# Recurrence, S4D convolution, gated scan and routed expert MLPs in one kernel

A Trainium2 kernel in Tile, and a series of changes to it. Each change is traced through the code, then its result is given.

The kernel runs a chunked recurrence, an S4D convolution, a gated scan with a shared MLP, and then 16 routed experts one after another. In `_experts` the rows of an expert are gathered ahead by the Pool queue, transposed on TensorE by `to_channels` into the split pair `xh` and `xl`, and multiplied through `gate_up` and `down`. The `gate_up` of an expert's first 256 columns runs outside any branch, while a `side` callback transposes the rows of the next expert; the rest runs inside a `tc.Switch` whose arm `z` finishes blocks 0 to `z` (for the last expert, block 0 is finished ahead of it). Pool `xe` holds two experts' pairs, `gp` holds the gathered rows from expert 2 on, and `fg` holds the rows of experts 0 and 1 and the staged weights. Tile derives the semaphores from the tile accesses, and `InOrder` adds same-engine ordering edges.

## The inputs

The reference program's inputs, by name, type and shape:

~~~text
x: float32 [8, 512, 256]
cond_1024: float32 [8, 256]
L0_cond_Wx: float32 [256, 256]
L0_cond_Wh: float32 [256, 256]
L0_cond_b: float32 [256]
L0_attn_A_log: float32 [64]
L0_attn_D: float32 [256]
L0_attn_C_re: float32 [256, 64]
L0_attn_C_im: float32 [256, 64]
L0_attn_log_dt: float32 [256]
L0_cond2_W_f: float32 [256, 256]
L0_cond2_b_f: float32 [256]
L0_cond2_W_i: float32 [256, 256]
L0_cond2_b_i: float32 [256]
L0_cond2_W_h: float32 [256, 256]
L0_cond2_b_h: float32 [256]
L0_ffn_router_w: float32 [256, 16]
L0_ffn_router_b: float32 [16]
L0_ffn_w_gate: float32 [16, 256, 352]
L0_ffn_w_up: float32 [16, 256, 352]
L0_ffn_w_down: float32 [16, 352, 256]
L0_ffn_sw_gate: float32 [256, 352]
L0_ffn_sw_up: float32 [256, 352]
L0_ffn_sw_down: float32 [352, 256]
~~~

## The kernel

This version passes the check below. Parts that the changes do not touch are left out, as marked.

~~~python
import numpy as np
from contextlib import ExitStack
import concourse.bass as bass
import concourse.tile as tile
from concourse import mybir
from concourse.masks import make_identity
F32 = mybir.dt.float32
F32R = mybir.dt.float32r
F16 = mybir.dt.float16
I32 = mybir.dt.int32
U32 = mybir.dt.uint32
AF = mybir.ActivationFunctionType
ALU = mybir.AluOpType
AX = mybir.AxisListType
PSUM = bass.MemoryType.PSUM
DRAM = bass.MemoryType.DRAM
B, T, D = 8, 512, 256
C, L, W, NCHEAP = 16, 32, 40, 20
NS = 64
CL = 64
GP = 16
NG = 128 // GP
E, F, CAP = 16, 352, 640
CARRY_TOL = 2e-6
WARM = 16
def body(tc, A, out, dbg=None):
    nc = tc.nc
    dbg = dbg or {}
    with ExitStack() as es:
        const = es.enter_context(tc.tile_pool(name="const", bufs=1))
        dram = es.enter_context(tc.tile_pool(name="dram", bufs=1, space=DRAM))
        ident = const.tile([128, 128], F32, name="ident")
        make_identity(nc, ident)
        idh = const.tile([128, 128], F16, name="idh")
        nc.vector.tensor_copy(idh, ident)
        h0T = const.tile([128, 2, B], F32, name="h0T")
        slab = es.enter_context(tc.tile_pool(name="slab", bufs=1))
# ... lines 38 to 45 left out
def carry_differs(nc, pool, pt, ident, s0, end):
    df = pool.tile([128, 2, 120], F32, tag="df", name="df", bufs=1)
    nc.vector.tensor_tensor(df, s0[:, :, 8:128], end[:, :, 0:120], ALU.subtract)
    mx = pool.tile([128, 1], F32, tag="mx", name="mx", bufs=1)
    nc.vector.tensor_reduce(mx, df.rearrange("p k n -> p (k n)"), AX.X, ALU.max, apply_absolute_value=True)
    p = pt.tile([128, 512], F32, tag="pt", name="p")
    nc.tensor.transpose(p[0:1, 0:128], mx, ident)
    m1 = pool.tile([1, 1], F32, tag="m1", name="m1", bufs=1)
    nc.vector.tensor_reduce(m1, p[0:1, 0:128], AX.X, ALU.max)
    flag = pool.tile([1, 1], I32, tag="flag", name="flag", bufs=1)
    nc.vector.tensor_scalar(flag, m1, CARRY_TOL, None, ALU.is_gt)
    return flag
def stage_rnn_conv(tc, A, es, ident, idh, h0T, slab, dram, dbg):
    nc = tc.nc
    xp = es.enter_context(tc.tile_pool(name="xp", bufs=1))
    x32 = xp.tile([128, 2, L, 128], F32, name="x32")
    tabs = es.enter_context(tc.tile_pool(name="tabs", bufs=1))
    tw = es.enter_context(tc.tile_pool(name="tw", bufs=1))
    cst = es.enter_context(tc.tile_pool(name="cst", bufs=1))
    pt = es.enter_context(tc.tile_pool(name="pt", bufs=1, space=PSUM))
    NB = 3
    tab = [tabs.tile([128, 6, 2, GP * NS], F16, name=f"tab{i}") for i in range(NB)]
    xw = slab.tile([128, L, 2, 2, 128], F16, tag="A", name="xw")
    H = slab.tile([128, 2, T, 2, B], F16, tag="B", name="H")
    NA = W - L
    order = list(range(L - NA, L)) + list(range(0, L - NA))
    S = 256.0
    with ExitStack() as r:
        wk = r.enter_context(tc.tile_pool(name="wk", bufs=2))
        wp = r.enter_context(tc.tile_pool(name="wp", bufs=1))
        pr = r.enter_context(tc.tile_pool(name="pr", bufs=2, space=PSUM))
        pw = r.enter_context(tc.tile_pool(name="pw", bufs=3, space=PSUM))
# ... lines 78 to 82 left out
        wz = tw.tile([128, 256], F16, tag="t2", name="wz")
        nc.vector.memset(wz, 0.0)
        pz = pt.tile([128, 512], F32, tag="pt", name="pz")
        for _ in range(WARM):
            nc.tensor.matmul(pz[:, 0:256], wz[:, 0:128], wz, start=True, stop=True)
        def weight(nm, q, tag):
            w = tw.tile([128, 2, 256], F32, tag=tag, name="w")
            q.dma_start(w, A[nm].rearrange("(k p) n -> p k n", p=128))
            hi = wp.tile([128, 2, 256], F16, name="hi" + nm)
            lo = wp.tile([128, 2, 256], F16, name="lo" + nm)
            nc.vector.tensor_scalar(hi, w, S, None, ALU.mult)
            nc.vector.scalar_tensor_tensor(lo, w, S, hi, ALU.mult, ALU.subtract)
            return hi, lo
        wxh, wxl = weight("L0_cond_Wx", nc.scalar, "t1")
        bias = wp.tile([128, 2], F32, name="bias")
# ... lines 98 to 100 left out
        s0 = wp.tile([128, 2, 128], F32, name="s0")
        end = wp.tile([128, 2, 128], F32, name="end")
        def xprep():
            for g in range(L // 4):
                t0 = order[g * 4]
                xh = wk.tile([128, 2, 512], F16, tag="xh", name="xh")
                xl = wk.tile([128, 2, 512], F16, tag="xl", name="xl")
# ... lines 108 to 112 left out
                for m in range(2):
                    p = pw.tile([128, 512], F32, tag="pw", name="pw")
# ... lines 115 to 122 left out
        def state(full):
            st = []
            for z in range(2):
                hs = wk.tile([128, 2, 2, 64], F16, tag=f"hs{z}", name="hs")
                st.append((hs[:, 0], hs[:, 1], wk.tile([128, 2, 64], F32, tag=f"hf{z}", name="hf", bufs=1) if full else None))
            return st
        def state_H(t):
            st = []
            for z in range(2):
                hl = []
                for q in range(2):
                    o = H[:, q, L - 1 - t, :, :]
                    hl.append(bass.AP(tensor=o.tensor, offset=o.offset + (C - 1 - z * 8) * L * 16,
                                      ap=[list(o.ap[0]), [8, 2], [-16 * L, 8], [1, 8]]))
                st.append((hl[0], hl[1], wk.tile([128, 2, 64], F32, tag=f"hf{z}", name="hf", bufs=1)))
            return st
        pmm = InOrder(tc, nc.tensor.matmul)
        def lanes(v, lo):
            return v[:, :, lo:64] if len(v.shape) == 3 else v
        def step(tau, coff, hin, cheap, dst, keep=None):
            for z in range(2):
                lo, n = max(coff - z * 64, 0), 64 - max(coff - z * 64, 0)
                x0 = z * 64 + lo - coff
                ps = pr.tile([128, 2, 64], F32, tag=f"pr{z}", name="ps")
# ... lines 147 to 155 left out
                if hf is not None:
                    hv = keep[:, :, z * 64 + lo:z * 64 + 64] if keep is not None else hf[:, :, lo:64]
                    nc.scalar.activation(hv, ps[:, :, lo:64], AF.Tanh, scale=1 / S)
                    nc.vector.tensor_tensor(lanes(low, lo), like(hv), lanes(hi, lo), ALU.subtract)
        def main_phase(side=None):
            st = state(False)
            for z in range(2):
                src = s0[:, :, z * 64:(z + 1) * 64]
                nc.vector.tensor_copy(st[z][0], src)
                nc.vector.tensor_tensor(st[z][1], src, st[z][0], ALU.subtract)
            for t in range(L):
                nx = state_H(t)
                step(t, 0, st, False, nx, end if t == L - 1 else None)
                st = nx
                if side is not None:
                    side(t)
# ... lines 172 to 210 left out
    U = slab.tile([128, 128, 2, 64], F16, tag="A", name="U")
    with ExitStack() as r:
        pu = r.enter_context(tc.tile_pool(name="pu", bufs=4, space=PSUM))
        n = 0
        for b in range(B):
            for hl in range(2):
                pp = pu.tile([128, 8, 128], F16, tag="pu", name="pp")
# ... lines 218 to 226 left out
    Y = U.rearrange("p q l n -> p q (l n)").bitcast(F32)
    with ExitStack() as r:
        pg = r.enter_context(tc.tile_pool(name="pg", bufs=2, space=PSUM))
        py = r.enter_context(tc.tile_pool(name="py", bufs=2, space=PSUM))
        cw = r.enter_context(tc.tile_pool(name="cw", bufs=2))
        tw2 = r.enter_context(tc.tile_pool(name="tw2", bufs=1))
        t3 = slab.tile([128, 6, 2, GP * NS], F16, tag="B", name="t3")
# ... lines 234 to 240 left out
        for g in range(NG * 2):
# ... lines 242 to 245 left out
            G = pg.tile([128, 8, 64], F32, tag="pg", name="G")
            Yp = py.tile([128, 8, 8, 8], F32, tag="py", name="Yp")
# ... lines 248 to 250 left out
            dm = cw.tile([128, 8, 8, 8], F32, tag="dm", name="dm")
            nc.gpsimd.tensor_tensor(dm, dec[:, g * 8:g * 8 + 8].unsqueeze(2).unsqueeze(3).broadcast_to([128, 8, 8, 8]),
                                    mask.unsqueeze(1).unsqueeze(1).broadcast_to([128, 8, 8, 8]), ALU.mult)
            S_ = cw.tile([128, 8, 8, 8], F32, tag="S", name="S")
            nc.vector.tensor_tensor_scan(fl(S_), fl(dm), G.rearrange("p q n -> p (q n)"), 0.0, ALU.mult, ALU.add)
            R = cw.tile([128, 2, 8, 8, 7], F16, tag="R", name="R")
# ... lines 257 to 272 left out
        x1 = slab.tile([128, 2, B, T], F32, tag="B", name="x1")
        px = r.enter_context(tc.tile_pool(name="px", bufs=3, space=PSUM))
        xv = x32.rearrange("p k t (c r b) -> p k b c r t", r=2, b=B)
        for b in range(B):
            for c4 in range(2):
                p = px.tile([128, 4, 2, 64], F32, tag="px", name="p")
# ... lines 279 to 286 left out
def s4d_tables(tc, A, cst, pt, ident, tab, dram):
    nc = tc.nc
    dtp = cst.tile([128, 128], F32, name="dtp")
    dtrow = cst.tile([128, 128], F32, name="dtrow")
    arow = cst.tile([128, NS], F32, name="arow")
    acol = cst.tile([128, 1], F32, name="acol")
    ct = cst.tile([128, 128], F32, name="ct")
    dcol = cst.tile([128, 2], F32, name="dcol")
# ... lines 295 to 306 left out
    dec = cst.tile([128, 128], F32, name="dec")
    nc.scalar.activation(dec, dta, AF.Exp, scale=-float(CL))
    tcol = cst.tile([128, NS], F32, name="tcol")
    nc.gpsimd.iota(tcol, [[1, NS]], base=1, channel_multiplier=0, allow_small_or_imprecise_dtypes=True)
    ri = cst.tile([128, 1], I32, name="ri")
    nc.gpsimd.iota(ri, [[0, 1]], base=0, channel_multiplier=1)
    nc.vector.tensor_scalar(ri, ri, 1, None, ALU.arith_shift_right)
    scol = cst.tile([128, 1], F32, name="scol")
    nc.vector.tensor_copy(scol, ri)
    nc.vector.tensor_scalar(scol, scol, -1.0, None, ALU.mult)
    ones2 = cst.tile([128, 2], F16, name="ones2")
# ... lines 318 to 320 left out
    mask = cst.tile([128, 8], F32, name="mask")
# ... lines 322 to 325 left out
    k0 = cst.tile([128, 2], F32, name="k0")
    one2 = cst.tile([128, 2], F32, name="one2")
    nc.vector.tensor_copy(one2, ones2)
    p = pt.tile([128, 512], F32, tag="pt", name="p")
    nc.tensor.matmul(p[:, 0:2], ct, one2, start=True, stop=True)
    nc.vector.tensor_tensor(k0, p[:, 0:2], dcol, ALU.add)
    k0hl = cst.tile([128, 2, 2], F16, name="k0hl")
    nc.vector.tensor_copy(k0hl[:, 0, :], k0)
    nc.vector.tensor_tensor(k0hl[:, 1, :], k0, k0hl[:, 0, :], ALU.subtract)
    KR = 2 * CL + 1
    kd = dram.tile([NG, 2, 2, KR, GP], F16, name="kd")
# ... lines 337 to 340 left out
    def table_values(g, tw, early):
        f2 = lambda v: v.rearrange("p a b -> p (a b)")
        sub = nc.gpsimd.tensor_tensor if early else nc.vector.tensor_tensor
        cp = nc.vector.tensor_copy if early else nc.scalar.copy
        hl = tw.tile([128, 4, GP * NS], F16, tag="hl", name="hl")
        h4 = hl.rearrange("p a (n q) -> p a n q", q=GP)
        for z in range(2):
            ps = slice(g * GP + z * 8, g * GP + z * 8 + 8)
            bp = lambda v: v[:, ps].unsqueeze(1).broadcast_to([128, NS, 8])
            bn = lambda v: v.unsqueeze(2).broadcast_to([128, NS, 8])
            ph, pl, qh, ql = (h4[:, a, :, z * 8:z * 8 + 8] for a in range(4))
            t2 = tw.tile([128, NS, 8], F32, tag="t2", name="t2")
# ... lines 353 to 355 left out
            cp(qh, t2)
            sub(ql, t2, qh, ALU.subtract)
        pk = pt.tile([128, GP, 2], F32, tag="pt", name="pk")
        qv = hl.rearrange("p a (t q) -> p a q t", q=GP)
# ... lines 360 to 362 left out
        kh = tw.tile([CL, 2, 2, GP], F16, tag="kh", name="kh")
        pkv = pk[0:CL].rearrange("p q h -> p h q")
        nc.vector.tensor_copy(kh[:, :, 0, :], pkv)
        nc.vector.tensor_tensor(kh[:, :, 1, :], pkv, kh[:, :, 0, :], ALU.subtract)
        nc.sync.dma_start(kd[g, :, :, CL + 1:KR, :].rearrange("h l t q -> t (h l) q"), kh.rearrange("p h l q -> p (h l) q"))
        for z in range(2):
            ps = slice(g * GP + z * 8, g * GP + z * 8 + 8)
            ph, pl = (h4[:, a, :, z * 8:z * 8 + 8] for a in range(2))
            t1 = tw.tile([128, NS, 8], F32, tag="t1", name="t1")
# ... lines 372 to 374 left out
            cp(ph, t1)
            sub(pl, t1, ph, ALU.subtract)
        return hl
    def place(g, hl, dst):
        for h in range(2):
            nc.sync.dma_start(dst[h::2, 0:2, h, :], hl[h::2, 0:2])
            nc.sync.dma_start(dst[h * 64:(h + 1) * 64, 2:4, h, :], hl[h * 64:(h + 1) * 64, 2:4])
            sl = kd[g, h, 0].rearrange("t q -> (t q)")[0:CL * GP]
            ap = bass.AP(tensor=sl.tensor, offset=sl.offset + GP, ap=[[GP, 64], [KR * GP, 2], [1, CL * GP]])
            nc.sync.dma_start(dst[h::2, 4:6, h, :], ap)
    return table_values, place, dec, mask
class InOrder:
    def __init__(self, tc, fn, last=None):
        self.tc, self.fn, self.last = tc, fn, last if last is not None else []
    @classmethod
    def joined(cls, other, fn):
        return cls(other.tc, fn, other.last)
    def __call__(self, *args, **kw):
        ins = self.fn(*args, **kw)
        if self.last:
            self.tc.add_manual_dep(ins.ins, self.last.pop().ins.name, mybir.DependencyInfo(mybir.DependencyClass.NoSync, mybir.DependencyReason.DATA),
                                   reason="table sets of ScalarE in turn")
        self.last.append(ins)
        return ins
def split_r(copy, tt, hi, lo, src):
    copy(hi, src)
    tt(lo, src, hi.bitcast(F32), ALU.subtract)
def stage_mlp(nc, fg, wg, wu, wd):
    r = [fg.tile([128, 2, F], F32, tag=tag, name="r") for tag in "fg"] + [fg.tile([128, 3, 256], F32, tag="f", name="r")]
    for t, w in zip(r, (wg, wu)):
        nc.sync.dma_start(t, w.rearrange("(k p) f -> p k f", p=128))
    nc.sync.dma_start(r[2][:, 0:2, :], wd[0:256, :].rearrange("(k p) d -> p k d", p=128))
    nc.sync.dma_start(r[2][0:96, 2, :], wd[256:352, :])
    return r
def weight_tiles(wsp):
    return ([wsp.tile([128, 2, 2, F], F32R, tag=t, name=t) for t in ("gh", "gl")]
            + [wsp.tile([128, 3, 256], F32R, tag=t, name=t) for t in ("dh", "dl")])
def split_mlp(r, W, copy, tt):
    gh, gl, dh, dl = W
    for gu in range(2):
        for k in range(2):
            split_r(copy, tt, gh[:, k, gu], gl[:, k, gu], r[gu][:, k])
            yield
    for n, k in ((128, slice(0, 2)), (96, slice(2, 3))):
        split_r(copy, tt, dh[:n, k], dl[:n, k], r[2][:n, k])
        yield
def prep_mlp(nc, fg, wsp, wg, wu, wd):
    W = weight_tiles(wsp)
    for _ in split_mlp(stage_mlp(nc, fg, wg, wu, wd), W, nc.scalar.copy, nc.vector.tensor_tensor):
        pass
    return W
FCH = ((0, 128), (128, 128), (256, 96))
def gate_up(nc, pgu, wk, W, xh, xl, n, acth, actl, o0, q, tags, side=None):
    gh, gl = W[0], W[1]
    for j, (f0, fw) in enumerate(FCH):
        pq = []
        for gu in range(2):
            p = pgu.tile([128, 512], F32, tag=tags[gu], name="p")
            c = 0
            for k in range(2):
                for (w, x) in ((gh, xh), (gl, xh), (gh, xl)):
                    q.mm(p[:fw, :n], w[:, k, gu, f0:f0 + fw], x[:, k, :], start=(c == 0), stop=(c == 5))
                    c += 1
            pq.append(p)
        sg = wk.tile([128, 512], F32, tag="sg", name="sg")
        q.act(sg[:fw, :n], pq[0][:fw, :n], AF.Silu)
        ac = sg
        q.tt(ac[:fw, :n], sg[:fw, :n], pq[1][:fw, :n], ALU.mult)
        q.copy(acth[:fw, j, o0:o0 + n], ac[:fw, :n])
        q.tt(actl[:fw, j, o0:o0 + n], ac[:fw, :n], acth[:fw, j, o0:o0 + n].bitcast(F32), ALU.subtract)
        if side:
            side(j)
class Free:
    def __init__(self, nc, act=None):
        self.mm, self.tp = nc.tensor.matmul, nc.tensor.transpose
        self.act, self.copy, self.tt = act or nc.scalar.activation, nc.scalar.copy, nc.vector.tensor_tensor
class Queues:
    def __init__(self, tc):
        nc = tc.nc
        self.mm = InOrder(tc, nc.tensor.matmul)
        self.tp = InOrder.joined(self.mm, nc.tensor.transpose)
        self.act = InOrder(tc, nc.scalar.activation)
        self.copy = InOrder.joined(self.act, nc.scalar.copy)
        self.tt = InOrder(tc, nc.vector.tensor_tensor)
        self.pool = InOrder(tc, nc.gpsimd.indirect_dma_start)
def down(mm, p, W, acth, actl, o0, stop):
    dh, dl = W[2], W[3]
    c = 0
    for j, (f0, fw) in enumerate(FCH):
        for (a, w) in ((acth, dh), (acth, dl), (actl, dh)):
            mm(p, a[:fw, j, o0:o0 + 128], w[:fw, j, :], start=(c == 0), stop=(stop and c == 8))
            c += 1
NT = B * T // 128
TRASH = B * T
def stage_ffn(tc, A, es, ident, h0T, x1, slab, dram, out, dbg):
    nc = tc.nc
    wsp = es.enter_context(tc.tile_pool(name="wsp", bufs=1))
    fg = es.enter_context(tc.tile_pool(name="fg", bufs=4))
    cs = es.enter_context(tc.tile_pool(name="cs2", bufs=1))
    hidT = slab.tile([128, 2, B, T], F32, tag="A", name="hidT")
    hidd = dram.tile([TRASH + 128, D], F32, name="hidd")
    rw = cs.tile([128, 2, E], F32, name="rw")
    nc.sync.dma_start(rw, A["L0_ffn_router_w"].rearrange("(k p) e -> p k e", p=128))
    rb = cs.tile([128, E], F32, name="rb")
    nc.gpsimd.dma_start(rb, A["L0_ffn_router_b"].partition_broadcast(128))
    ioh = cs.tile([128, 128], F16, name="ioh")
    nc.gpsimd.iota(ioh, [[1, 128]], base=0, channel_multiplier=0, allow_small_or_imprecise_dtypes=True)
    ioe = cs.tile([128, E], F32, name="ioe")
    nc.gpsimd.iota(ioe, [[1, E]], base=0, channel_multiplier=0, allow_small_or_imprecise_dtypes=True)
    pcol = cs.tile([128, 1], F32, name="pcol")
    nc.gpsimd.iota(pcol, [[0, 1]], base=0, channel_multiplier=1, allow_small_or_imprecise_dtypes=True)
    tri = cs.tile([128, 128], F16, name="tri")
    nc.vector.tensor_scalar(tri, ioh, pcol, None, ALU.is_gt)
    ones = cs.tile([128, 128], F16, name="ones")
    nc.vector.memset(ones, 1.0)
    p2048 = cs.tile([128, 1], F32, name="p2048")
    nc.vector.tensor_scalar(p2048, pcol, 2048.0, None, ALU.add)
    tokv = cs.tile([128, NT], F32, name="tokv")
    nc.gpsimd.iota(tokv[:, 0:NT // 2], [[128, NT // 2]], base=-2048, channel_multiplier=1, allow_small_or_imprecise_dtypes=True)
    nc.gpsimd.iota(tokv[:, NT // 2:NT], [[128, NT // 2]], base=1, channel_multiplier=1, allow_small_or_imprecise_dtypes=True)
    one32 = cs.tile([128, 1], F32, name="one32")
    nc.vector.memset(one32, 1.0)
    one32 = one32.broadcast_to([128, T])
    acc = cs.tile([128, E], F16, name="acc")
    nc.vector.memset(acc, 0.0)
    with tc.tile_pool(name="zp", bufs=1) as zp:
        zrow = zp.tile([128, D], F32, name="zrow")
# ... lines 502 to 504 left out
    idx = cs.tile([128, E * CAP // 128], I32, name="idx")
    wsl = cs.tile([128, E * CAP // 128], F32, name="wsl")
    arms = cs.tile([1, E], I32, name="arms")
    with ExitStack() as s2:
        W0 = _gates_and_shared(tc, A, s2, ident, h0T, x1, hidT, hidd, out, cs, fg, wsp,
                          (rw, rb, ioh, ioe, p2048, tri, ones, tokv, one32, acc, idx, wsl, arms), dbg)
    if "hidT" in dbg:
        nc.sync.dma_start(dbg["hidT"].rearrange("(k p) b t -> p k b t", p=128), hidT)
        return
    _experts(tc, A, ident, hidd, out, fg, wsp, slab, W0, idx, wsl, arms)
def _gates_and_shared(tc, A, es, ident, h0T, x1, hidT, hidd, out, cs, fg, wsp, K, dbg):
    nc = tc.nc
    rw, rb, ioh, ioe, p2048, tri, ones, tokv, one32, acc, idx, wsl, arms = K
    GROUPS = [(0,), (1, 2), (3, 4), (5, 6), (7,)]
    gwp = es.enter_context(tc.tile_pool(name="gwp", bufs=1))
    onp = es.enter_context(tc.tile_pool(name="onp", bufs=1))
    sm = es.enter_context(tc.tile_pool(name="sm", bufs=1))
    wk = es.enter_context(tc.tile_pool(name="wk2", bufs=1))
    wk2 = es.enter_context(tc.tile_pool(name="wk3", bufs=2))
    swp = es.enter_context(tc.tile_pool(name="swp", bufs=1))
    pg = es.enter_context(tc.tile_pool(name="pg2", bufs=4, space=PSUM))
    pd = es.enter_context(tc.tile_pool(name="pd", bufs=2, space=PSUM))
    prt = es.enter_context(tc.tile_pool(name="prt", bufs=1, space=PSUM))
    pmap = es.enter_context(tc.tile_pool(name="pmap", bufs=1, space=PSUM))
    gw = {}
    for nm in "fih":
        hi = gwp.tile([128, 2, 256], F32R, name="gwh" + nm)
        lo = gwp.tile([128, 2, 256], F32R, name="gwl" + nm)
        tmp = fg.tile([128, 2, 256], F32, tag="g", name="gtmp")
        nc.sync.dma_start(tmp, A["L0_cond2_W_" + nm].rearrange("(k p) h -> p k h", p=128))
        for k in range(2):
            split_r(nc.scalar.copy, nc.vector.tensor_tensor, hi[:, k], lo[:, k], tmp[:, k])
        gw[nm] = (hi, lo)
    gb = gwp.tile([128, 3, 2], F32, name="gb")
    for j, nm in enumerate("fih"):
        nc.sync.dma_start(gb[:, j, :], A["L0_cond2_b_" + nm])
    SW = []
    mp = pmap.tile([128, 240], F32, name="mp")
    fl = lambda t: t.rearrange("p a b -> p (a b)")
    tact = InOrder(tc, nc.scalar.activation)
    tload = InOrder.joined(tact, nc.scalar.preload_act_table_set)
    state = {}
    def gates_a(b):
        xh = wk2.tile([128, 2, T], F32R, tag="xh", name="xh")
        xl = wk2.tile([128, 2, T], F32R, tag="xl", name="xl")
        nc.scalar.copy(xh, x1[:, :, b, :])
        nc.gpsimd.tensor_tensor(xl, x1[:, :, b, :], xh.bitcast(F32), ALU.subtract)
        def mm(nm, m):
            p = pg.tile([128, T], F32, tag="pg", name="p")
            hi, lo = gw[nm]
            c = 0
            for (w, x) in ((hi, xh), (lo, xh), (hi, xl)):
                for k in range(2):
                    nc.tensor.matmul(p, w[:, k, m * 128:(m + 1) * 128], x[:, k, :], start=(c == 0), stop=(c == 5))
                    c += 1
            return p
        f = fg.tile([128, 2, T], F32, tag="f", name="f")
        g = fg.tile([128, 2, T], F32, tag="g", name="g")
# ... lines 563 to 570 left out
    def gates_b1(bs):
        for b in bs:
            f, g = state[b]
            tact(fl(g), fl(g), AF.Ln)
            tact(fl(f), fl(f), AF.Ln)
        for b in bs:
            f, g = state[b]
            for m in range(2):
                nc.gpsimd.tensor_tensor(f[:, m], f[:, m], g[:, m], ALU.subtract)
                nc.vector.tensor_tensor_scan(f[:, m], one32, f[:, m], 0.0, ALU.mult, ALU.add)
                nc.gpsimd.tensor_tensor(g[:, m, 1:T], g[:, m, 1:T], f[:, m, 0:T - 1], ALU.add)
    def gates_b2(bs):
        for b in bs:
            f, g = state[b]
            i = hidT[:, :, b, :]
            for m in range(2):
                tact(g[:, m], g[:, m], AF.Exp, bias=f[:, m, T - 1:T], scale=-1.0)
                nc.vector.tensor_tensor(i[:, m], i[:, m], g[:, m], ALU.mult)
                nc.vector.tensor_tensor_scan(g[:, m], one32, i[:, m], 0.0, ALU.mult, ALU.add)
            tact(fl(f), fl(f), AF.Exp)
            for m in range(2):
                nc.vector.scalar_tensor_tensor(i[:, m], f[:, m], h0T[:, m, b:b + 1], g[:, m], ALU.mult, ALU.add)
            del state[b]
    def hid_rows(b):
        for z in range(2):
            pq = pd.tile([128, 2, 2, 128], F32, tag="pt", name="pq")
            for j in range(2):
                for k in range(2):
                    nc.tensor.transpose(pq[:, j, k], hidT[:, k, b, (2 * z + j) * 128:(2 * z + j + 1) * 128], ident)
            ht = wk.tile([128, 2, 256], F32, tag="ht", name="ht")
            nc.scalar.copy(ht.rearrange("p j d -> p (j d)"), pq.rearrange("p j k d -> p (j k d)"))
            r0 = b * T + z * 256
            nc.sync.dma_start(hidd[r0:r0 + 256, :].rearrange("(j p) d -> p j d", p=128), ht)
    def route1(bs):
        NJ = 4 * len(bs)
        lp = prt.tile([128, NJ, E], F32, tag="lp", name="lp")
# ... lines 607 to 609 left out
        lg = sm.tile([128, NJ, E], F32, tag="lg", name="lg", bufs=2)
        nc.vector.tensor_tensor(lg, lp, rb.unsqueeze(1).broadcast_to([128, NJ, E]), ALU.add)
        mx = sm.tile([128, NJ, 8], F32, tag="mx", name="mx")
        mi = sm.tile([128, NJ, 8], U32, tag="mi", name="mi")
        for j in range(NJ):
            nc.vector.max(mx[:, j], lg[:, j])
            nc.vector.max_index(mi[:, j], mx[:, j], lg[:, j])
        nc.vector.tensor_tensor(lg, lg, mx[:, :, 0:1].broadcast_to([128, NJ, E]), ALU.subtract)
        pv = sm.tile([128, NJ, 2], F32, tag="pv", name="pv", bufs=2)
        nc.vector.tensor_tensor(pv, mx[:, :, 0:2], mx[:, :, 0:1].broadcast_to([128, NJ, 2]), ALU.subtract)
        ix = sm.tile([128, NJ, 2], F32, tag="ix", name="ix")
        nc.vector.tensor_copy(ix, mi[:, :, 0:2])
        oh = sm.tile([128, NJ * 2, E], F32, tag="oh", name="oh")
        nc.vector.tensor_tensor(oh, fl(ix).unsqueeze(2).broadcast_to([128, NJ * 2, E]),
                                ioe.unsqueeze(1).broadcast_to([128, NJ * 2, E]), ALU.is_equal)
        ohs = sm.tile([128, NJ, E], F16, tag="ohs", name="ohs")
        ov = oh.rearrange("p (j k) e -> p j k e", k=2)
        nc.vector.tensor_tensor(ohs, ov[:, :, 0], ov[:, :, 1], ALU.add)
        pp = prt.tile([128, NJ, E], F32, tag="lp", name="pp")
# ... lines 629 to 632 left out
        tot = sm.tile([128, E], F32, tag="tot", name="tot")
# ... lines 634 to 637 left out
        pos = sm.tile([128, NJ * 2], F32, tag="pos", name="pos")
        nc.vector.tensor_reduce(pos, oh, AX.X, ALU.add)
        ge = sm.tile([128, NJ * 2], F32, tag="ge", name="ge")
        nc.vector.tensor_scalar(ge, pos, CAP - 0.5, 20480.0, ALU.is_gt, ALU.mult)
        nc.vector.tensor_tensor(pos, pos, ge, ALU.add)
        nc.vector.scalar_tensor_tensor(pos, fl(ix), float(CAP), pos, ALU.mult, ALU.add)
        si = sm.tile([128, 2, NJ * 2], I32, tag="si", name="si")
        nc.vector.tensor_copy(si[:, 0], pos)
        nc.vector.tensor_scalar(si[:, 1], si[:, 0], 7, None, ALU.arith_shift_right)
        nc.vector.tensor_scalar(si[:, 0], si[:, 0], 127, None, ALU.bitwise_and)
        sf = sm.tile([128, 2, NJ * 2], F16, tag="sf", name="sf", bufs=2)
        nc.vector.tensor_copy(sf, si)
        return lg, pv, sf
    def route2(bs, st):
        lg, pv, sf = st
        NJ = 4 * len(bs)
        tact(fl(lg), fl(lg), AF.Exp)
        tact(fl(pv), fl(pv), AF.Exp)
        z = sm.tile([128, NJ, 1], F32, tag="z", name="z")
# ... lines 657 to 663 left out
        val = sm.tile([128, NJ * 2, 3], F16, tag="val", name="val")
        nc.vector.tensor_copy(val[:, :, 0].rearrange("p (j k) -> p j k", k=2),
                              tokv[:, bs[0] * 4:bs[0] * 4 + NJ].unsqueeze(2).broadcast_to([128, NJ, 2]))
        nc.vector.tensor_copy(val[:, :, 1], fl(pv))
        nc.vector.tensor_tensor(val[:, :, 2], fl(pv), val[:, :, 1], ALU.subtract)
        QH = 4
        for z in range(NJ * 2 // QH):
            qs = slice(z * QH, (z + 1) * QH)
            a1 = onp.tile([128, QH, 128], F16, tag="a1", name="a1")
            nc.vector.tensor_tensor(a1, ioh.unsqueeze(1).broadcast_to([128, QH, 128]),
                                    sf[:, 0, qs].unsqueeze(2).broadcast_to([128, QH, 128]), ALU.is_equal)
            o1 = onp.tile([128, QH, 80], F16, tag="o1", name="o1")
            nc.vector.tensor_tensor(o1, ioh[:, 0:80].unsqueeze(1).broadcast_to([128, QH, 80]),
                                    sf[:, 1, qs].unsqueeze(2).broadcast_to([128, QH, 80]), ALU.is_equal)
            b1 = onp.tile([128, QH, 3, 80], F16, tag="b1", name="b1")
            nc.vector.tensor_tensor(b1, o1.unsqueeze(2).broadcast_to([128, QH, 3, 80]),
                                    val[:, qs].unsqueeze(3).broadcast_to([128, QH, 3, 80]), ALU.mult)
            for q in range(QH):
                nc.tensor.matmul(mp, a1[:, q], b1[:, q].rearrange("p v c -> p (v c)"), start=(bs[0] == 0 and z == 0 and q == 0),
                                 stop=(bs[-1] == B - 1 and z == NJ * 2 // QH - 1 and q == QH - 1))
    def shared(b):
        hh = wk2.tile([128, 2, T], F32R, tag="xh", name="hh")
        hl = wk2.tile([128, 2, T], F32R, tag="xl", name="hl")
        nc.scalar.copy(hh, hidT[:, :, b, :])
        nc.vector.tensor_tensor(hl, hidT[:, :, b, :], hh.bitcast(F32), ALU.subtract)
        acth = wk2.tile([128, 3, T], F32R, tag="acth", name="acth")
        actl = wk2.tile([128, 3, T], F32R, tag="actl", name="actl")
        gate_up(nc, pg, wk2, SW, hh, hl, T, acth, actl, 0, Free(nc, tact), ("pg", "pg"))
        nc.gpsimd.tensor_tensor(x1[:, :, b, :], x1[:, :, b, :], hidT[:, :, b, :], ALU.add)
        for z in range(2):
            y = wk.tile([128, 2, 256], F32, tag="y", name="y")
            p = pd.tile([128, 2, 256], F32, tag="pt", name="p")
            for j in range(2):
                t0 = (2 * z + j) * 128
                tmm = InOrder(tc, nc.tensor.matmul) if j == 0 else tmm
                down(tmm, p[:, j], SW, acth, actl, t0, True)
                for k in range(2):
                    tmm(p[:, j, k * 128:(k + 1) * 128], x1[:, k, b, t0:t0 + 128], ident, start=False, stop=True, skip_group_check=True)
            nc.scalar.copy(y.rearrange("p j d -> p (j d)"), p.rearrange("p j d -> p (j d)"))
            r0 = b * T + z * 256
            nc.sync.dma_start(out[r0:r0 + 256, :].rearrange("(j p) d -> p j d", p=128), y)
    LNEXP = "natural_log_exp_and_others"
    rt = {}
    n = len(GROUPS)
    def gates(g):
        for b in GROUPS[g]:
            gates_a(b)
    def hidden(g):
        gates_b2(GROUPS[g])
        if g + 1 < n:
            gates_b1(GROUPS[g + 1])
        if g:
            route2(GROUPS[g - 1], rt.pop(g - 1))
        rt[g] = route1(GROUPS[g])
        for b in GROUPS[g]:
            hid_rows(b)
# ... lines 720 to 739 left out
    t0 = cs.tile([128, 80], F32, name="t0")
    t1 = cs.tile([128, 80], F32, name="t1")
# ... lines 742 to 748 left out
    ct = prt.tile([128, 2, 80], F32, tag="lp", name="ct")
    nc.tensor.matmul(ct[0:1, 0, 0:E], ones[:, 0:1], acc, start=True, stop=True)
    arm = cs.tile([1, E, NBK - 1], F32, name="arm")
    for z in range(NBK - 1):
        nc.vector.tensor_scalar(arm[:, :, z], ct[0:1, 0, 0:E], 128.5 + 128 * z, None, ALU.is_gt)
    armf = cs.tile([1, E], F32, name="armf")
# ... lines 755 to 757 left out
    pool_q = nc.gpsimd.indirect_dma_start
    rows = []
    for e in range(2):
        rows.append(row_tiles(fg))
        for j in range(NBK):
            gather(pool_q, hidd, idx, e * NBK + j, rows[e][j])
    for b in late + list(GROUPS[-1]):
        shared(b)
    return W0, rows, pool_q
NBK = CAP // 128
PRI = 1000
def row_tiles(fg):
    ra = fg.tile([128, 4, D], F32, tag="f", name="ra")
    rb = fg.tile([128, D], F32, tag="g", name="rb")
    return [ra[:, j] for j in range(4)] + [rb]
def gather(pool_q, hidd, idx, blk, row):
    pool_q(out=row, out_offset=None, in_=hidd[:, :],
           in_offset=bass.IndirectOffsetOnAxis(ap=idx[:, blk:blk + 1], axis=0))
AHEAD = 5
HD = 256
def _experts(tc, A, ident, hidd, out, fg, wsp, slab, W0, idx, wsl, arms):
    nc = tc.nc
    with ExitStack() as es:
        xe = es.enter_context(tc.tile_pool(name="xe", bufs=2))
        wso = es.enter_context(tc.tile_pool(name="wso", bufs=1))
        ap = es.enter_context(tc.tile_pool(name="ap", bufs=1))
        wk = es.enter_context(tc.tile_pool(name="wk4", bufs=2))
        yp = es.enter_context(tc.tile_pool(name="yp", bufs=6))
        gp = es.enter_context(tc.tile_pool(name="gp", bufs=AHEAD * NBK))
        pgu = es.enter_context(tc.tile_pool(name="pgu2", bufs=2, space=PSUM))
        pd = es.enter_context(tc.tile_pool(name="pd2", bufs=2, space=PSUM))
        ptt = es.enter_context(tc.tile_pool(name="ptt2", bufs=2, space=PSUM))
        def xtiles():
            return [xe.tile([128, 2, CAP], F32R, tag=t, name=t) for t in ("xh", "xl")]
        def to_channels(x, j, row, q):
            p = ptt.tile([128, 2, 128], F32, tag="pt", name="p")
            for k in range(2):
                q.tp(p[:, k, :], row[:, k * 128:(k + 1) * 128], ident)
            xh, xl = (t[:, :, j * 128:(j + 1) * 128] for t in x)
            q.copy(xh, p)
            q.tt(xl, p, xh.bitcast(F32), ALU.subtract)
        def stage(e):
            return stage_mlp(nc, fg, *(A["L0_ffn_w_" + nm][e] for nm in ("gate", "up", "down"))) if e < E else None
        def third():
            n = (2 * 2 * F, 3 * 256)
            w = slab.tile([128, 2 * sum(n)], F32R, tag="A", name="w3")
            o = (0, n[0], 2 * n[0], 2 * n[0] + n[1], 2 * sum(n))
            v = [w[:, o[i]:o[i + 1]] for i in range(4)]
            return [t.rearrange("p (k g f) -> p k g f", k=2, g=2) for t in v[:2]] + [t.rearrange("p (k d) -> p k d", k=3) for t in v[2:]]
        def tiles(e):
            return third() if e % 3 == 2 else weight_tiles((wsp, wso)[e % 3])
        W0, rows, pool_q = W0
        free = Free(nc)
        def ask(e, j, fn):
            if e < E and j < NBK:
                gather(fn, hidd, idx, e * NBK + j, rows[e][j])
        _, arm = nc.values_load_multi_w_load_instructions(arms[0:1, :], min_val=0, max_val=NBK - 1)
        x = xtiles()
        for j in range(NBK):
            to_channels(x, j, rows[0][j], free)
        Ws = {0: W0, 1: tiles(1)}
        for _ in split_mlp(stage(1), Ws[1], free.copy, free.tt):
            pass
        staged = stage(2)
        for e in range(2, AHEAD):
            rows.append([gp.tile([128, D], F32, tag="rows", name="r") for _ in range(NBK)])
            for j in range(NBK):
                ask(e, j, pool_q)
        for e in range(E):
            xh, xl = x
            W = Ws.pop(e)
            act = [[ap.tile([128, 3, n], F32R, tag=f"act{z}{h}", name="act") for h in range(2)] for z, n in enumerate((HD, CAP - HD))]
            def up(c0, c1, q, side=None):
                z = c0 >= HD
                gate_up(nc, pgu, wk, W, xh[:, :, c0:c1], xl[:, :, c0:c1], c1 - c0, act[z][0], act[z][1], c0 - HD * z, q, ("gu0", "gu1"), side)
            def block(j, q):
                z = j * 128 >= HD
                p = pd.tile([128, 256], F32, tag="pd", name="p")
                down(q.mm, p, W, act[z][0], act[z][1], j * 128 - HD * z, True)
                y = yp.tile([128, D], F32, tag="y", name="y")
                blk = e * NBK + j
                q.act(y, p, AF.Copy, scale=wsl[:, blk:blk + 1])
                q.pool(out=out[:, :], out_offset=bass.IndirectOffsetOnAxis(ap=idx[:, blk:blk + 1], axis=0),
                       in_=y, in_offset=None, compute_op=ALU.add)
            q = Queues(tc)
            last = e + 1 == E
            nx = None if last else xtiles()
            if last:
                up(0, HD, q)
                block(0, q)
            else:
                up(0, HD, q, lambda j: [to_channels(nx, t, rows[e + 1][t], q) for t in ((0,), (1, 2), (3, 4))[j]])
            x = nx
# ... lines 851 to 853 left out
            if e + AHEAD < E:
                rows.append([gp.tile([128, D], F32, tag="rows", name="r") for _ in range(NBK)])
            for z in tc.Switch({nc.tensor.engine: arm[e], nc.scalar.engine: arm[e], nc.vector.engine: arm[e], nc.gpsimd.engine: arm[e]}, NBK):
                q = Queues(tc)
                if last:
                    for j in range(1, z + 1):
                        block(j, q)
                        if j % 2 == 1 and j < z:
                            up((j + 1) * 128, min(j + 3, z + 1) * 128, q)
                    continue
                sp = split_mlp(now, Ws[e + 2], q.copy, q.tt) if e + 2 < E else iter(())
                ask(e + AHEAD, 0, q.pool)
                if z > 1:
                    next(sp, None)
                    next(sp, None)
                    up(HD, (z + 1) * 128, q)
                for j in range(z + 1):
                    block(j, q)
                    next(sp, None)
                    ask(e + AHEAD, j + 1, q.pool)
                for j in range(z + 2, NBK):
                    ask(e + AHEAD, j, q.pool)
                for _ in sp:
                    pass
_INS = ['x', 'cond_1024', 'L0_cond_Wx', 'L0_cond_Wh', 'L0_cond_b', 'L0_attn_A_log', 'L0_attn_D', 'L0_attn_C_re',
        'L0_attn_log_dt', 'L0_cond2_W_f', 'L0_cond2_b_f', 'L0_cond2_W_i', 'L0_cond2_b_i', 'L0_cond2_W_h',
        'L0_cond2_b_h', 'L0_ffn_router_w', 'L0_ffn_router_b', 'L0_ffn_w_gate', 'L0_ffn_w_up', 'L0_ffn_w_down',
        'L0_ffn_sw_gate', 'L0_ffn_sw_up', 'L0_ffn_sw_down']
def laid_out(inputs):
    r = {k: np.asarray(inputs[k]) for k in _INS}
    r["x"] = r["x"].reshape(B, C, L, D).transpose(3, 2, 1, 0).reshape(D, L, C * B)
    r["cond_1024"] = r["cond_1024"].reshape(B, 2, 128).transpose(2, 1, 0)
    r["L0_attn_C_re"] = r["L0_attn_C_re"].reshape(2, 128, NS).transpose(0, 2, 1).reshape(128, 128)
    for nm in ("L0_cond_b", "L0_attn_D", "L0_cond2_b_f", "L0_cond2_b_i", "L0_cond2_b_h"):
        r[nm] = r[nm].reshape(2, 128).T
    for nm in ("L0_cond2_W_f", "L0_cond2_W_i", "L0_cond2_W_h"):
        r[nm] = r[nm].T
    return {k: np.ascontiguousarray(v) for k, v in r.items()}
def kernel(**inputs):
    import concourse.bacc as bacc
# ... lines 894 to 896 left out
    for name, a in laid_out(inputs).items():
        arrays[f"in_{name}_dram"] = a
        aps[name] = nc.dram_tensor(f"in_{name}_dram", a.shape, mybir.dt.from_np(a.dtype), kind="ExternalInput").ap()
    out = nc.dram_tensor("out_dram", (B * T + 128, D), F32, kind="ExternalOutput").ap()
    with tile.TileContext(nc, schedule_with_timeline_sim=True) as tc:
        body(tc, aps, out)
    r = run_bass_kernel_spmd(nc, [arrays], core_ids=[0])
    return r.results[0]["out_dram"][:B * T].reshape(B, T, D)
~~~

## The check

Each version is built for the chip and then run in the instruction-level simulator with its race detector on. The run must end, and the outputs must be finite and agree with the reference within bounds. A version can fail by a data race (a PSUM bank conflict among them), a semaphore race, a deadlock, NaN or inf, wrong values, a read of memory that it has not written, or a refusal by the build. The simulator fills memory that was never written with NaN and refuses most reads of bytes that still belong to an earlier tile. Tile gives a tile its slot at its first write; tiles of one tag take their slots in the order in which the code first writes them, while other ready work may be reordered; a deadlock over slots is found when the kernel is built.

## Change 1, to the kernel above

~~~diff
--- before.py
+++ after.py
@@ -843,10 +843,11 @@
             last = e + 1 == E
             nx = None if last else xtiles()
             if last:
-                up(0, HD, q)
+                up(0, 128, q)
+                up(128, HD, q)
                 block(0, q)
             else:
-                up(0, HD, q, lambda j: [to_channels(nx, t, rows[e + 1][t], q) for t in ((0,), (1, 2), (3, 4))[j]])
+                up(0, HD, q, lambda j: [to_channels(nx, t, rows[e + 1][t], q) for t in (range(j, NBK, 3) if e == 0 else range(j, min(j + 1, 2)))])
             x = nx
             now, staged = staged, stage(e + 3)
             if e + 2 < E:
~~~

The change has the `side` callback transpose all five blocks when `e == 0` and blocks 0 and 1 otherwise, and splits the last expert's first `up` in two. Two things are to be checked: whether `xh` and `xl` hold columns `HD` to `CAP` for every expert whose arm reads them, and whether the `range(j, NBK, 3)` calls cover each block of expert 1 once.

For `e == 0` the callback serves expert 1; for later `e` it runs `range(j, min(j + 1, 2))`, which is block 0, block 1 and nothing for j = 0, 1, 2. Expert 0 is complete from the loop over `range(NBK)`. Expert 2 therefore gets columns 0 to 255 of `xh` and `xl`, and the arms hold `up` and `block` calls with no transposes.

Pool `xe` has two slots per tag: expert 0 takes one, expert 1 the other, and expert 2 takes expert 0's when its Switch is over. Columns 256 to 639 there are still expert 0's bytes. At e = 2 an arm with `z > 1` runs `up(HD, (z + 1) * 128, q)`, and `gate_up` reads `xh` from column 256 on. The simulator refuses most reads of an earlier tile's bytes, and this one; a chip would compute blocks 2 to `z` of expert 2 on expert 0's rows.

The `range(j, NBK, 3)` calls give 0 and 3, then 1 and 4, then 2: each block of expert 1 once. That place holds and does not help expert 2.

Verdict: it reads memory that it has not written, or goes out of bounds.

Result: the version read memory that it had not written, or went out of bounds.

~~~text
RuntimeError: Attempt to read data for sbuf tensor xh_9886 (id: 766) accessed memory that's potentially conflicting with
  - xh_9132 (line 791, 
~~~

## Change 2, to the kernel above

~~~diff
--- before.py
+++ after.py
@@ -863,11 +863,12 @@
                     continue
                 sp = split_mlp(now, Ws[e + 2], q.copy, q.tt) if e + 2 < E else iter(())
                 ask(e + AHEAD, 0, q.pool)
-                if z > 1:
-                    next(sp, None)
-                    next(sp, None)
-                    up(HD, (z + 1) * 128, q)
+                for j in range(2, z + 1):
+                    to_channels((xh, xl), j, rows[e][j], q)
                 for j in range(z + 1):
+                    if j == 1 and z > 1:
+                        next(sp, None)
+                        up(HD, (z + 1) * 128, q)
                     block(j, q)
                     next(sp, None)
                     ask(e + AHEAD, j + 1, q.pool)
~~~

The change transposes blocks 2 to `z` of `rows[e]` again inside the `tc.Switch` arms and moves `up(HD, ...)` after `block(0, q)`. Two things are to be checked: whether `rows[e + AHEAD]` can get its `gp` slots in every arm while `rows[e]` is still read there, and whether the `fg` slots of `rows[0]` and `rows[1]` stay theirs until those reads end.

`gp` has 25 slots, and `rows[e + AHEAD]` is first written by five `ask` calls inside expert `e`'s Switch. The Switch is scheduled as one unit, so it needs five free slots, and a tile of `rows[e]` read in its arms is released after it. Blocks 0 and 1 of `rows[e]` are last read by the callback at `e - 1`, blocks 2 to 4 now by the arms of `e`.

The Switches of e = 0 and 1 need 20 and 23 slots. At e = 2, `rows[2]` and `rows[3]` hold 3 each and `rows[4]` to `rows[6]` hold 15: 21 held, 4 free, 5 wanted for `rows[7]`. The three of `rows[2]` come back after this Switch. The other 18 wait for later `to_channels` calls, whose `ptt` tiles follow the arms' own in code order. The Switch waits for itself.

In `fg`, `rows[0]`, `rows[1]` and `stage(2)` fill the four `f` slots. `stage(3)` waits for the Switch of e = 0, which takes no `fg` slot, runs, and frees three. That place holds.

Verdict: it deadlocks.

Result: the version deadlocked.

~~~text
DeadlockException: Deadlock detected!
Tile r_12662 (needed by I-12665, InstDMACopy from kernel.py::405) is waiting for a slot of tag 'g' of pool 'fg' (bufs=4); all of that tag's slots are held by r_10001, r_10667, r_11333, r_11996.
Tile r_11332 (needed by I-11335, InstDMACopy from kernel.py::405) is waiting for a slot of tag 'f' of pool 'fg' (bufs=4); all of that tag's slots are held by r_10000, r_10002, r_10666, r_10668.
[cut]
~~~

## Change 3, to the kernel above

~~~diff
--- before.py
+++ after.py
@@ -773,7 +773,7 @@
 def gather(pool_q, hidd, idx, blk, row):
     pool_q(out=row, out_offset=None, in_=hidd[:, :],
            in_offset=bass.IndirectOffsetOnAxis(ap=idx[:, blk:blk + 1], axis=0))
-AHEAD = 5
+AHEAD = 4
 HD = 256
 def _experts(tc, A, ident, hidd, out, fg, wsp, slab, W0, idx, wsl, arms):
     nc = tc.nc
@@ -783,7 +783,7 @@
         ap = es.enter_context(tc.tile_pool(name="ap", bufs=1))
         wk = es.enter_context(tc.tile_pool(name="wk4", bufs=2))
         yp = es.enter_context(tc.tile_pool(name="yp", bufs=6))
-        gp = es.enter_context(tc.tile_pool(name="gp", bufs=AHEAD * NBK))
+        gp = es.enter_context(tc.tile_pool(name="gp", bufs=(AHEAD + 1) * NBK))
         pgu = es.enter_context(tc.tile_pool(name="pgu2", bufs=2, space=PSUM))
         pd = es.enter_context(tc.tile_pool(name="pd2", bufs=2, space=PSUM))
         ptt = es.enter_context(tc.tile_pool(name="ptt2", bufs=2, space=PSUM))
@@ -843,10 +843,11 @@
             last = e + 1 == E
             nx = None if last else xtiles()
             if last:
-                up(0, HD, q)
+                up(0, 128, q)
+                up(128, HD, q)
                 block(0, q)
             else:
-                up(0, HD, q, lambda j: [to_channels(nx, t, rows[e + 1][t], q) for t in ((0,), (1, 2), (3, 4))[j]])
+                up(0, HD, q, lambda j: [to_channels(nx, t, rows[e + 1][t], q) for t in (range(j, NBK, 3) if e == 0 else range(j, min(j + 1, 2)))])
             x = nx
             now, staged = staged, stage(e + 3)
             if e + 2 < E:
@@ -856,18 +857,22 @@
             for z in tc.Switch({nc.tensor.engine: arm[e], nc.scalar.engine: arm[e], nc.vector.engine: arm[e], nc.gpsimd.engine: arm[e]}, NBK):
                 q = Queues(tc)
                 if last:
-                    for j in range(1, z + 1):
-                        block(j, q)
-                        if j % 2 == 1 and j < z:
-                            up((j + 1) * 128, min(j + 3, z + 1) * 128, q)
+                    for j in range(2, z + 1):
+                        to_channels((xh, xl), j, rows[e][j], q)
+                    for j in range(2, z + 1):
+                        up(j * 128, (j + 1) * 128, q)
+                        block(j - 1, q)
+                    if z:
+                        block(z, q)
                     continue
                 sp = split_mlp(now, Ws[e + 2], q.copy, q.tt) if e + 2 < E else iter(())
                 ask(e + AHEAD, 0, q.pool)
-                if z > 1:
-                    next(sp, None)
-                    next(sp, None)
-                    up(HD, (z + 1) * 128, q)
+                for j in range(2, z + 1):
+                    to_channels((xh, xl), j, rows[e][j], q)
                 for j in range(z + 1):
+                    if j == 1 and z > 1:
+                        next(sp, None)
+                        up(HD, (z + 1) * 128, q)
                     block(j, q)
                     next(sp, None)
                     ask(e + AHEAD, j + 1, q.pool)
~~~

The change gathers four experts ahead with `(AHEAD + 1) * NBK` buffers in `gp`, and moves the transposes of blocks 2 to `z` into the `tc.Switch` arms. Two things are to be checked: whether `gp` and `fg` can give each new tile a slot while `rows[e]` is read inside the arms, and whether each expert's arm has every `xh` and `xl` column it reads written.

With `AHEAD` = 4, `rows[2]` and `rows[3]` are gathered before the loop and `gp` has 5 * 5 = 25 slots. Blocks 0 and 1 of `rows[e + 1]` are released after the callback at `e` for e of 1 or more; blocks 2 to 4 after the Switch of `e + 1`. The Switch of e = 0 needs 10 + 5 slots, that of e = 1 needs 3 + 10 + 5. From e = 2 on it is 3 + 3 + 10 held and 5 new, 21 of 25.

In `fg`, `rows[0]`, `rows[1]` and `stage(2)` fill the four `f` slots. `stage(3)` gets its two after the Switch of e = 0, which needs no new `fg` tile. `rows[1]` keeps one until the Switch of e = 1, which needs none either, and `stage(4)` gets its second after that.

Experts 0 and 1 receive all five blocks outside the arms. Every later expert has blocks 0 and 1 from the callback, and its arm transposes 2 to `z` before `up` reads columns 256 to `(z + 1) * 128`. The last arm runs `up` for block j, then `block(j - 1, q)`, and ends with `block(z, q)`: blocks 1 to `z` once each, after `block(0, q)` outside.

Verdict: it passes the check.

Result: the version passed the check.

## Change 4, to the kernel above

~~~diff
--- before.py
+++ after.py
@@ -787,15 +787,17 @@
         pgu = es.enter_context(tc.tile_pool(name="pgu2", bufs=2, space=PSUM))
         pd = es.enter_context(tc.tile_pool(name="pd2", bufs=2, space=PSUM))
         ptt = es.enter_context(tc.tile_pool(name="ptt2", bufs=2, space=PSUM))
-        def xtiles():
-            return [xe.tile([128, 2, CAP], F32R, tag=t, name=t) for t in ("xh", "xl")]
-        def to_channels(x, j, row, q):
-            p = ptt.tile([128, 2, 128], F32, tag="pt", name="p")
-            for k in range(2):
-                q.tp(p[:, k, :], row[:, k * 128:(k + 1) * 128], ident)
-            xh, xl = (t[:, :, j * 128:(j + 1) * 128] for t in x)
-            q.copy(xh, p)
-            q.tt(xl, p, xh.bitcast(F32), ALU.subtract)
+        def to_channels(rows, q):
+            xh = xe.tile([128, 2, CAP], F32R, tag="xh", name="xh")
+            xl = xe.tile([128, 2, CAP], F32R, tag="xl", name="xl")
+            for j in range(NBK):
+                p = ptt.tile([128, 2, 128], F32, tag="pt", name="p")
+                for k in range(2):
+                    q.tp(p[:, k, :], rows[j][:, k * 128:(k + 1) * 128], ident)
+                sl = slice(j * 128, (j + 1) * 128)
+                q.copy(xh[:, :, sl], p)
+                q.tt(xl[:, :, sl], p, xh[:, :, sl].bitcast(F32), ALU.subtract)
+                yield xh, xl
         def stage(e):
             return stage_mlp(nc, fg, *(A["L0_ffn_w_" + nm][e] for nm in ("gate", "up", "down"))) if e < E else None
         def third():
@@ -812,9 +814,8 @@
             if e < E and j < NBK:
                 gather(fn, hidd, idx, e * NBK + j, rows[e][j])
         _, arm = nc.values_load_multi_w_load_instructions(arms[0:1, :], min_val=0, max_val=NBK - 1)
-        x = xtiles()
-        for j in range(NBK):
-            to_channels(x, j, rows[0][j], free)
+        for x in to_channels(rows[0], free):
+            pass
         Ws = {0: W0, 1: tiles(1)}
         for _ in split_mlp(stage(1), Ws[1], free.copy, free.tt):
             pass
@@ -840,14 +841,12 @@
                 q.pool(out=out[:, :], out_offset=bass.IndirectOffsetOnAxis(ap=idx[:, blk:blk + 1], axis=0),
                        in_=y, in_offset=None, compute_op=ALU.add)
             q = Queues(tc)
-            last = e + 1 == E
-            nx = None if last else xtiles()
-            if last:
-                up(0, HD, q)
-                block(0, q)
-            else:
-                up(0, HD, q, lambda j: [to_channels(nx, t, rows[e + 1][t], q) for t in ((0,), (1, 2), (3, 4))[j]])
-            x = nx
+            turn = to_channels(rows[e + 1], q) if e + 1 < E else iter(())
+            def side(j):
+                nonlocal x
+                for _ in range((1, 2, 2)[j]):
+                    x = next(turn, x)
+            up(0, HD, q, side)
             now, staged = staged, stage(e + 3)
             if e + 2 < E:
                 Ws[e + 2] = tiles(e + 2)
@@ -855,18 +854,12 @@
                 rows.append([gp.tile([128, D], F32, tag="rows", name="r") for _ in range(NBK)])
             for z in tc.Switch({nc.tensor.engine: arm[e], nc.scalar.engine: arm[e], nc.vector.engine: arm[e], nc.gpsimd.engine: arm[e]}, NBK):
                 q = Queues(tc)
-                if last:
-                    for j in range(1, z + 1):
-                        block(j, q)
-                        if j % 2 == 1 and j < z:
-                            up((j + 1) * 128, min(j + 3, z + 1) * 128, q)
-                    continue
                 sp = split_mlp(now, Ws[e + 2], q.copy, q.tt) if e + 2 < E else iter(())
-                ask(e + AHEAD, 0, q.pool)
                 if z > 1:
                     next(sp, None)
                     next(sp, None)
                     up(HD, (z + 1) * 128, q)
+                ask(e + AHEAD, 0, q.pool)
                 for j in range(z + 1):
                     block(j, q)
                     next(sp, None)
~~~

The change turns `to_channels` into a generator that owns `xh` and `xl`, drives it from `side`, and sends the last expert through the common arm code. Two things are to be checked: whether `side` draws all five blocks before `x` serves the next expert, and whether the last expert still computes and scatters each of blocks 0 to `z` exactly once.

`gate_up` calls `side` with j = 0, 1, 2, and `(1, 2, 2)[j]` draws 1 + 2 + 2 = 5 times. Each draw runs the generator to its next `yield`, which follows the `q.tt` of that block, so the fifth draw has written block 4. All draws yield the same `xh` and `xl`, created at the first one. `up` reads the outer `xh, xl`, bound at the top of the iteration, so the change of `x` takes effect at the next expert, with all 640 columns written. For expert 0 the `for x in to_channels(rows[0], free)` loop exhausts the generator.

At e = 15 `turn` is empty and `next(turn, x)` returns `x`. `up(0, HD, q, side)` fills `act[0]`. `sp` is empty, and `ask` does nothing because `e < E` fails for 20. An arm with `z > 1` fills `act[1]` with one `up` of at most 384 columns, inside the 512 fp32 that the Trainium skill's PSUM page gives a bank. `for j in range(z + 1)` then computes and scatters blocks 0 to `z` once each; the `block(0, q)` outside the arm is gone.

Verdict: it passes the check.

Result: the version passed the check.

## Change 5, on top of change 3

~~~diff
--- before.py
+++ after.py
@@ -843,11 +843,10 @@
             last = e + 1 == E
             nx = None if last else xtiles()
             if last:
-                up(0, 128, q)
-                up(128, HD, q)
+                up(0, HD, q)
                 block(0, q)
             else:
-                up(0, HD, q, lambda j: [to_channels(nx, t, rows[e + 1][t], q) for t in (range(j, NBK, 3) if e == 0 else range(j, min(j + 1, 2)))])
+                up(0, HD, q, lambda j: [to_channels(nx, t, rows[e + 1][t], q) for t in ((0,), (1, 2), (3, 4))[j]])
             x = nx
             now, staged = staged, stage(e + 3)
             if e + 2 < E:
@@ -867,7 +866,7 @@
                     continue
                 sp = split_mlp(now, Ws[e + 2], q.copy, q.tt) if e + 2 < E else iter(())
                 ask(e + AHEAD, 0, q.pool)
-                for j in range(2, z + 1):
+                for j in range(2, z + 1) if e > 1 else ():
                     to_channels((xh, xl), j, rows[e][j], q)
                 for j in range(z + 1):
                     if j == 1 and z > 1:
~~~

The change returns all five transposes to the `side` callback, keeps those inside non-last arms only for `e > 1`, and restores the single `up(0, HD, q)` for the last expert. Two things are to be checked: whether `rows[e]` keeps its `gp` slots until the second transposes have read it, and whether `xh` and `xl` are complete for experts 0 and 1 without the transposes in the arm.

In the version it starts from, `AHEAD` is 4 and `gp` has 25 slots. For e of 1 or more, blocks 0 and 1 of `rows[e + 1]` are last read by the callback at `e`; blocks 2 to 4 are read there and again in the arms of `e + 1`, so their slots stay theirs until that Switch ends. At e of 2 or more, `rows[e]` and `rows[e + 1]` hold 3 each, the next two experts 10, and `rows[e + 4]` takes 5: 21 of 25. The Switches of e = 0 and 1 need 15 and 18.

Expert 0 gets blocks 0 to 4 from the loop over `range(NBK)` ahead of the experts. Expert 1 gets them from the callback at e = 0, whose tuples `(0,)`, `(1, 2)`, `(3, 4)` name each block once. Neither arm needs a transpose. For later experts the arm rewrites columns with the same rows ahead of `up`, ordered by Tile on `xh` and `xl`.

For the last expert `up(0, HD, q)` fills columns 0 to 255 of `act[0]`, which `block(0, q)` and the arm's block 1 read.

Verdict: it passes the check.

Result: the version passed the check.

## Change 6, on top of change 3

~~~diff
--- before.py
+++ after.py
@@ -773,7 +773,7 @@
 def gather(pool_q, hidd, idx, blk, row):
     pool_q(out=row, out_offset=None, in_=hidd[:, :],
            in_offset=bass.IndirectOffsetOnAxis(ap=idx[:, blk:blk + 1], axis=0))
-AHEAD = 4
+AHEAD = 5
 HD = 256
 def _experts(tc, A, ident, hidd, out, fg, wsp, slab, W0, idx, wsl, arms):
     nc = tc.nc
@@ -783,7 +783,7 @@
         ap = es.enter_context(tc.tile_pool(name="ap", bufs=1))
         wk = es.enter_context(tc.tile_pool(name="wk4", bufs=2))
         yp = es.enter_context(tc.tile_pool(name="yp", bufs=6))
-        gp = es.enter_context(tc.tile_pool(name="gp", bufs=(AHEAD + 1) * NBK))
+        gp = es.enter_context(tc.tile_pool(name="gp", bufs=AHEAD * NBK))
         pgu = es.enter_context(tc.tile_pool(name="pgu2", bufs=2, space=PSUM))
         pd = es.enter_context(tc.tile_pool(name="pd2", bufs=2, space=PSUM))
         ptt = es.enter_context(tc.tile_pool(name="ptt2", bufs=2, space=PSUM))
@@ -813,7 +813,7 @@
                 gather(fn, hidd, idx, e * NBK + j, rows[e][j])
         _, arm = nc.values_load_multi_w_load_instructions(arms[0:1, :], min_val=0, max_val=NBK - 1)
         x = xtiles()
-        for j in range(NBK):
+        for j in range(2):
             to_channels(x, j, rows[0][j], free)
         Ws = {0: W0, 1: tiles(1)}
         for _ in split_mlp(stage(1), Ws[1], free.copy, free.tt):
@@ -847,7 +847,7 @@
                 up(128, HD, q)
                 block(0, q)
             else:
-                up(0, HD, q, lambda j: [to_channels(nx, t, rows[e + 1][t], q) for t in (range(j, NBK, 3) if e == 0 else range(j, min(j + 1, 2)))])
+                up(0, HD, q, lambda j: to_channels(nx, j, rows[e + 1][j], q) if j < 2 else None)
             x = nx
             now, staged = staged, stage(e + 3)
             if e + 2 < E:
~~~

The change gathers five experts ahead with `AHEAD * NBK` buffers in `gp`, and transposes only blocks 0 and 1 outside the arms for every expert. Two things are to be checked: whether experts 0 and 1 get blocks 2 to `z` of `xh` and `xl` before `up` reads them, and whether `rows[e + AHEAD]` finds free `gp` slots in every arm that still reads `rows[e]`.

The arms keep `for j in range(2, z + 1)` with `to_channels((xh, xl), j, rows[e][j], q)` for every `e`. Experts 0 and 1 get blocks 0 and 1 outside, from `range(2)` and from the callback, and blocks 2 to `z` in the arm before `up(HD, (z + 1) * 128, q)` reads exactly those. The first place holds.

`gp` has 25 slots, and the Switch, one unit to the scheduler, first writes the five tiles of `rows[e + 5]`. At e = 0 it needs 15 + 5. At e = 1 blocks 0 and 1 of `rows[2]` are free, so 3 + 15 + 5 = 23 fit. At e = 2, `rows[2]` holds 3, `rows[3]` holds 3, and `rows[4]`, `rows[5]`, `rows[6]` hold 15. Of 25, 21 are held and 4 free, while `rows[7]` needs 5.

The three tiles of `rows[2]` are read in this Switch's own arms and released after it. The other 18 are read by later `to_channels` calls, whose `ptt` tiles must be first written after those of these arms. No slot can come back before the Switch starts, and it cannot start.

Verdict: it deadlocks.

Result: the version deadlocked.

~~~text
DeadlockException: Deadlock detected!
Tile r_12557 (needed by I-12560, InstDMACopy from kernel.py::405) is waiting for a slot of tag 'g' of pool 'fg' (bufs=4); all of that tag's slots are held by r_10607, r_11258, r_11906, r_9956.
Tile r_11257 (needed by I-11260, InstDMACopy from kernel.py::405) is waiting for a slot of tag 'f' of pool 'fg' (bufs=4); all of that tag's slots are held by r_10606, r_10608, r_9955, r_9957.
Tile r_10617 (needed by I-10622, BassTileSwitchBlock from kernel.py::857) is waiting for a slot of tag 'rows' of pool 'gp' (bufs=25); only 21 of that tag's slots are held (by r_9176, r_9177, r_9178, r_9196, r_9197, r_9198, r_9214, r_9215, r_9216, r_9217, r_9218, r_9315, r_9316, r_9317, r_9318, r_9319, r_9966, r_9967, r_9968, r_9969, r_9970), but this control-flow block can't start until as many are free as its body uses.
[cut]
~~~

## Change 7, on top of change 3

~~~diff
--- before.py
+++ after.py
@@ -847,7 +847,7 @@
                 up(128, HD, q)
                 block(0, q)
             else:
-                up(0, HD, q, lambda j: [to_channels(nx, t, rows[e + 1][t], q) for t in (range(j, NBK, 3) if e == 0 else range(j, min(j + 1, 2)))])
+                up(0, HD, q, lambda j: to_channels(nx, j, rows[e + 1][j], q) if j < 2 else None)
             x = nx
             now, staged = staged, stage(e + 3)
             if e + 2 < E:
@@ -867,7 +867,7 @@
                     continue
                 sp = split_mlp(now, Ws[e + 2], q.copy, q.tt) if e + 2 < E else iter(())
                 ask(e + AHEAD, 0, q.pool)
-                for j in range(2, z + 1):
+                for j in range(2, z + 1) if e > 1 else ():
                     to_channels((xh, xl), j, rows[e][j], q)
                 for j in range(z + 1):
                     if j == 1 and z > 1:
~~~

The change limits the `side` callback to blocks 0 and 1 for every expert, and runs the transposes inside the non-last arms only for `e > 1`. Two things are to be checked: whether expert 0 has all its `xh` and `xl` columns from the loop before the experts, and whether expert 1 has columns `HD` to `CAP` written before its arm calls `up`.

In the version it starts from, `for j in range(NBK)` ahead of the experts transposes all five blocks of `rows[0]`. Expert 0 thus has 640 columns in `xh` and `xl`, and its arm needs no transpose. The first place holds.

Expert 1's pair is written by the callback at e = 0. `gate_up` calls it with j = 0, 1, 2, and `if j < 2` leaves blocks 0 and 1, columns 0 to 255. At e = 1 the arm's loop runs over `()`, because `e > 1` is false. Block 2 and those behind it reach neither tile.

An arm of e = 1 with `z > 1`, taken above 256 rows where the mean is 2 * 4096 / 16 = 512, runs `up(HD, (z + 1) * 128, q)` after `block(0, q)`. The first matmul of `gate_up` reads `xh` from column 256. Expert 1 sits in the second `xe` slot, unused by any earlier expert, so those bytes still belong to closed pools of `_gates_and_shared`. The read is refused; a chip would use the leftover values.

Verdict: it reads memory that it has not written, or goes out of bounds.

Result: the version read memory that it had not written, or went out of bounds.

~~~text
RuntimeError: Attempt to read data for sbuf tensor xh_9233 (id: 719) accessed memory that's potentially conflicting with
  - gwli_6609 (line 532, 
~~~

## Change 8, on top of change 3

~~~diff
--- before.py
+++ after.py
@@ -783,7 +783,7 @@
         ap = es.enter_context(tc.tile_pool(name="ap", bufs=1))
         wk = es.enter_context(tc.tile_pool(name="wk4", bufs=2))
         yp = es.enter_context(tc.tile_pool(name="yp", bufs=6))
-        gp = es.enter_context(tc.tile_pool(name="gp", bufs=(AHEAD + 1) * NBK))
+        gp = es.enter_context(tc.tile_pool(name="gp", bufs=AHEAD * NBK))
         pgu = es.enter_context(tc.tile_pool(name="pgu2", bufs=2, space=PSUM))
         pd = es.enter_context(tc.tile_pool(name="pd2", bufs=2, space=PSUM))
         ptt = es.enter_context(tc.tile_pool(name="ptt2", bufs=2, space=PSUM))
@@ -867,7 +867,7 @@
                     continue
                 sp = split_mlp(now, Ws[e + 2], q.copy, q.tt) if e + 2 < E else iter(())
                 ask(e + AHEAD, 0, q.pool)
-                for j in range(2, z + 1):
+                for j in range(2, z + 1) if e > 1 else ():
                     to_channels((xh, xl), j, rows[e][j], q)
                 for j in range(z + 1):
                     if j == 1 and z > 1:
~~~

The change cuts `gp` to `AHEAD * NBK` buffers and runs the transposes inside the non-last arms only for `e > 1`. Two things are to be checked: whether experts 0 and 1 have every `xh` and `xl` column their arms read, and whether each `rows[e + AHEAD]` tile can get a `gp` slot at its first write while arms of the same `tc.Switch` read `rows[e]`.

Expert 0 is transposed in full by the loop over `range(NBK)`. Expert 1 is transposed at e = 0, where `range(j, NBK, 3)` yields 0 and 3, 1 and 4, then 2. Dropping the arm transposes for `e` of 0 and 1 leaves every column written, so the first place holds.

With `AHEAD` = 4 the pool `gp` now has 20 slots. The Switch of `e` is one unit and first writes the five tiles of `rows[e + 4]`. At e = 0 that is 10 + 5. At e = 1, blocks 2 to 4 of `rows[2]` plus `rows[3]` and `rows[4]` make 13, and 18 fit. At e = 2 the callback has freed blocks 0 and 1 of `rows[3]`; `rows[2]` holds 3, `rows[3]` 3, `rows[4]` and `rows[5]` 10. With 16 held, 4 are free and `rows[6]` needs 5.

The tiles of `rows[2]` are released only after the arms of this Switch. The remaining 13 wait for later `to_channels` calls, whose `ptt` tiles come after the arms' `ptt` tiles. The Switch waits for slots that only its own end sets free.

Verdict: it deadlocks.

Result: the version deadlocked.

~~~text
DeadlockException: Deadlock detected!
Tile r_12507 (needed by I-12510, InstDMACopy from kernel.py::405) is waiting for a slot of tag 'g' of pool 'fg' (bufs=4); all of that tag's slots are held by r_10557, r_11208, r_11856, r_9936.
Tile r_11207 (needed by I-11210, InstDMACopy from kernel.py::405) is waiting for a slot of tag 'f' of pool 'fg' (bufs=4); all of that tag's slots are held by r_10556, r_10558, r_9935, r_9937.
Tile r_10567 (needed by I-10572, BassTileSwitchBlock from kernel.py::857) is waiting for a slot of tag 'rows' of pool 'gp' (bufs=20); only 16 of that tag's slots are held (by r_9191, r_9192, r_9193, r_9211, r_9212, r_9213, r_9325, r_9326, r_9327, r_9328, r_9329, r_9946, r_9947, r_9948, r_9949, r_9950), but this control-flow block can't start until as many are free as its body uses.
[cut]
~~~
